# A change to a kernel

A Trainium2 kernel in raw Bass. Each change is traced through the code before it is run; then its result is given, and at the end why.

## The inputs

From the reference program:

~~~python
kernel_name = 'mk_adaln_d1_jaxref_r4_345ef3'
~~~

The reference program's inputs, by name, type and shape:

~~~text
L0_attn_x: float32 [16, 512, 256]
L0_attn_w_qkv: float32 [256, 768]
L0_attn_w_proj: float32 [256, 256]
L0_attn_b_proj: float32 [256]
L0_ffn_router_weight: float32 [16, 256]
L0_ffn_router_bias: float32 [16]
L0_ffn_w_gate: float32 [16, 128, 256]
L0_ffn_w_up: float32 [16, 128, 256]
L0_ffn_w_down: float32 [16, 256, 128]
L0_c: float32 [16, 256]
L0_wmod: float32 [256, 1536]
~~~

## The kernel

This version passes the check below. Parts that the changes do not touch are left out, as marked.

~~~python
from contextlib import ExitStack
import numpy as np
import concourse.bass as bass
from concourse import mybir
ALU = mybir.AluOpType
ACT = mybir.ActivationFunctionType
F32 = mybir.dt.float32
F32R = mybir.dt.float32r
BF16 = mybir.dt.bfloat16
AX_X = mybir.AxisListType.X
P = 128
BATCH, SEQ, DIM = 16, 512, 256
HEADS, HD = 16, 16
EXPERTS, INNER = 16, 128
GROUPS, TOP_GROUPS, TOP_K = 4, 2, 4
ROUTED_SCALE = 2.5
EPS = 1e-5
TILES = SEQ // P
KC = DIM // P
PAIRS = HEADS // 2
STRIP = 64
MROW = 48
OG = 4
SCALE = HD ** -0.5
NEG = -1e9
S_FILLS = 7
# ... lines 27 to 39 stand in the diff
    def at(self, b, k):
        return b * self.per + k
def wait(eng, signal, b, k):
    value = signal.at(b, k)
    if isinstance(value, int) and value <= 0:
        return
    eng.wait_ge(signal.sem, value)
def wait_apart(eng, signal, b, k, passed):
    wait(eng, signal, b, k)
    eng.sem_inc(passed.sem, 1)
def build(nc, x, wqkv, wproj, bproj, rw, rbias, wex, ct, wmod, cosq, sinq, tril_bias, ident, pick, out):
    with ExitStack() as ctx:
        def sb(name, shape, dt=F32):
            return ctx.enter_context(nc.sbuf_tensor(name, shape, dt))
# ... lines 54 to 60 left out
        w_part = [sb(n, [P, EXPERTS, EXPERT_W], F32R) for n in ("w_high", "w_low")]
# ... lines 62 to 64 left out
        idn = sb("idn", [P, P])
# ... lines 66 to 72 left out
        x_in = sb("x_in", [P, TILES, DIM])
        x1 = sb("x1", [P, TILES, DIM])
        x1_prev = sb("x1_prev", [P, TILES, DIM])
        h2_part = [sb(n, [P, KC, SEQ], F32R) for n in ("h2_high", "h2_low")]
# ... lines 77 to 80 left out
        OT = sb("OT", [P, HEADS // OG, SEQ])
# ... lines 82 to 88 left out
        cT = sb("cT", [2 * EXPERTS, SEQ], F32R)
# ... lines 90 to 92 left out
        mv = sb("mv", [P, TILES, 2])
        vare = sb("vare", [P, TILES])
# ... lines 95 to 101 stand in the diff
        QS, KS = stacks[:, 0], stacks[:, 1]
        flat = probs[:, :, :].rearrange("p a n -> p (a n)")
        h1T = flat[:, 0:KC * SEQ].rearrange("p (c n) -> p c n", c=KC)
        onT = flat[:, KC * SEQ:2 * KC * SEQ].rearrange("p (c n) -> p c n", c=KC)
        h2T = onT
        R = flat[:, 0:KC * SEQ].rearrange("p (i n) -> p i n", i=16)
        w_mod = [flat[:, 0:6 * DIM], OT[:, :, :].rearrange("p g n -> p (g n)")[:, 0:6 * DIM]]
        c_sb, c_e, c_d, c_r, c_s = (flat[:, 6 * DIM + i * 32:6 * DIM + i * 32 + 32] for i in range(5))
        gfin = flat[0:BATCH, 6 * DIM + 160:9 * DIM + 160].rearrange("p (t n) -> p t n", t=3)
        g16, sg16 = work[0:BATCH, 0, :], work[0:BATCH, 1, :]
        b16 = o_tok[0:BATCH, 0, :]
        stage = [t[:, :, :].rearrange("p t d -> p (t d)")[:, 0:EXPERT_W] for t in (x1, x1_prev)]
        ps_s = ps("ps_s", [P, 2, SEQ])
        ps_t = ps("ps_t", [P, 2, SEQ])
        ps_o = ps("ps_o", [P, SEQ])
# ... lines 117 to 119 left out
        gate_dram = nc.dram_tensor("gate_dram", (BATCH, 3, DIM), F32).ap()
# ... lines 121 to 123 left out
        expert_in = [signal(f"expert_in{i}", 0) for i in range(2)]
        w_high_done = signal("w_high_done", 0)
        w_low_done = signal("w_low_done", 0)
        setup_v = signal("setup_v", 0)
# ... lines 128 to 131 left out
        gates_out = signal("gates_out", 0)
# ... lines 133 to 153 left out
        exp_done = signal("exp_done", HEADS * T_FILLS)
# ... lines 155 to 158 left out
        h2_high = signal("h2_high", KC)
        h2_low = signal("h2_low", KC)
# ... lines 161 to 164 left out
        stack_ready = signal("stack_ready", 4 * TILES)
# ... lines 166 to 173 left out
        ln2 = signal("ln2", 4)
# ... lines 175 to 177 left out
        o_tok_ready = signal("o_tok_ready", TILES)
# ... lines 179 to 188 left out
        rstd2 = signal("rstd2", 1)
        out_ready = signal("out_ready", 2)
        ve_passed = signal("ve_passed", 0)
        po_passed = signal("po_passed", 0)
        LAST = BATCH - 1
        def every_batch(eng, first, middle, last):
            first(0)
            with eng.Fori(1, LAST) as b:
                middle(b)
# ... lines 198 to 204 stand in the diff
            def dram_x(b):
                return x[b].rearrange("(t p) d -> p t d", p=P)
            def gate_rows(b, lo, hi):
                src = gate_dram[b, lo:hi, :]
                return bass.AP(src.tensor, src.offset, [[0, P], [DIM, hi - lo], [1, DIM]]) if isinstance(b, int) \
                    else gate_dram[bass.ds(b, 1), lo:hi, :].broadcast_to([P, hi - lo, DIM])
            sp.dma_start(x_in[:], dram_x(0)).then_inc(x_loaded.sem, 16)
            sp.dma_start(c_sb, ct).then_inc(mod_in.sem, 16)
            for c in range(KC):
                sp.dma_start(w_mod[c], wmod[:, c, :]).then_inc(mod_in.sem, 16)
            sp.dma_start(b16, bproj.broadcast_to([BATCH, DIM])).then_inc(mod_in.sem, 16)
            sp.dma_start(idn[:], ident).then_inc(consts_in.sem, 16)
            sp.dma_start(cos_t[:], cosq).then_inc(consts_in.sem, 16)
            sp.dma_start(sin_t[:], sinq).then_inc(consts_in.sem, 16)
            sp.dma_start(mask[:], tril_bias).then_inc(consts_in.sem, 16)
            sp.dma_start(pick_f[:], pick).then_inc(consts_in.sem, 16)
            sp.dma_start(rb[:], rbias.broadcast_to([P, EXPERTS])).then_inc(consts_in.sem, 16)
# ... lines 222 to 236 stand in the diff
                wait(sp, stored, b - 1, 32)
                sp.dma_start(x1_prev[:], x1[:]).then_inc(prev_copied.sem, 16)
                wait(sp, y_ready, b - 1, 2)
                sp.dma_start(gate_b[:], gate_rows(b, 1, 2).rearrange("p o d -> p (o d)")).then_inc(gateb_loaded.sem, 16)
            def store(b):
                dst = out[b].rearrange("(t p) d -> p t d", p=P)
                for f in range(2):
                    wait(sp, out_ready, b, f + 1)
                    sp.dma_start(dst[:, 2 * f:2 * f + 2, :], x1_prev[:, 2 * f:2 * f + 2, :]).then_inc(stored.sem, 16)
            def batch(b, moe, more):
                if more:
                    wait(sp, h1_tr, b, KC)
                    wait(sp, h2_tr, b - 1, KC)
                    sp.dma_start(x_in[:], dram_x(b + 1)).then_inc(x_loaded.sem, 16)
# ... lines 251 to 256 stand in the diff
                sp.dma_start(gates[:, 1, :], gate_rows(b, 2, 3).rearrange("p o d -> p (o d)")).then_inc(gates_loaded.sem, 16)
                if moe:
                    store(b - 1)
            every_batch(sp, lambda b: batch(b, False, True), lambda b: batch(b, True, True),
# ... lines 261 to 263 left out
            sp.wait_ge(stored.sem, 32 * BATCH)
        @block.tensor
        def _(pe):
            mm = nc.tensor.matmul
            def fill_s(b, p, k):
# ... lines 269 to 346 left out
            def unit(b, u):
                gate(b, u)
                up(b, u)
                if u:
                    down(b, u - 1)
            def attention(b, moe):
                m = b - 1
                for p in range(PAIRS):
# ... lines 355 to 387 left out
                    if moe:
                        down(m, u[1] - 1)
# ... lines 390 to 398 stand in the diff
                for c in range(KC):
                    bank = ps_s[:, c, :]
                    for t in range(TILES):
                        ins = nc.tensor.transpose(bank[:, t * P:(t + 1) * P], x_in[:, t, c * P:(c + 1) * P], idn[:])
                    ins.then_inc(h1_tr.sem, 1)
            def qkv(b, t):
                if t == 0:
                    wait(pe, h1_ready, b, KC)
                wait(pe, roped, b, t)
                wait(pe, v_ready, b, t)
                hT = [h1T[:, c, t * P:(t + 1) * P] for c in range(KC)]
                for c in range(KC):
                    mm(ps_s[:, 0, :], hT[c], w_qkv[:, c, 0:2 * DIM], start=c == 0, stop=c == KC - 1)
                at = (t % 2) * DIM
# ... lines 413 to 424 stand in the diff
                    bank, src = ps_t[:, f % 2, :], (QS, KS)[k // 2]
                    for j in range(4):
                        p = 4 * (k % 2) + j
                        ins = nc.tensor.transpose(
                            bank[:, j * P:(j + 1) * P], src[:, 2 * p:2 * p + 2, :].rearrange("p h r -> p (h r)"), idn[:])
                    ins.then_inc(stack_tr.sem, 1)
# ... lines 431 to 443 stand in the diff
                    for c in range(KC):
                        at = (t % 2) * DIM + c * P
                        ins = nc.tensor.transpose(ps_o[:, at:at + P], o_tok[:, t, c * P:(c + 1) * P], idn[:])
                    if t % 2:
                        ins.then_inc(on_tr.sem, 1)
            def project(b, f):
                wait(pe, on_ready, b, f + 1)
                for t in (2 * f, 2 * f + 1):
                    for c in range(KC):
                        ins = mm(ps_o[:, (t % 2) * DIM:(t % 2 + 1) * DIM], onT[:, c, t * P:(t + 1) * P],
                                 w_proj[:, c, :], start=c == 0, stop=c == KC - 1)
                ins.then_inc(proj_done.sem, 1)
            def h2_transposes(b, c):
                if c == 0:
                    wait(pe, ln2, b, 4)
                wait(pe, h2_ready, b, c)
                for t in range(TILES):
                    ins = nc.tensor.transpose(ps_o[:, t * P:(t + 1) * P], x_in[:, t, c * P:(c + 1) * P], idn[:])
                ins.then_inc(h2_tr.sem, 1)
            def logits(b):
                wait(pe, h2_ready, b, KC)
                for t in range(TILES):
                    for c in range(KC):
                        ins = mm(ps_o[:, t * EXPERTS:(t + 1) * EXPERTS], h2T[:, c, t * P:(t + 1) * P],
                                 w_router[:, c, :], start=c == 0, stop=c == KC - 1)
                ins.then_inc(logits_done.sem, 1)
            def weight_transposes(b):
                wait(pe, router, b, ROUTER_STEPS)
                for t in range(TILES):
                    ins = nc.tensor.transpose(ps_o[0:2 * EXPERTS, t * P:(t + 1) * P], cs[:, t, :], idn[:])
                ins.then_inc(c_tr.sem, 1)
            def tail(b, moe, more):
                n, m = b + 1, b - 1
                def tail_unit(u):
                    if moe:
                        unit(m, UNITS - IN_TAIL + u)
                if more:
                    wait(pe, s_used, b, PAIRS * S_FILLS)
# ... lines 482 to 536 stand in the diff
            for i, (a, col) in enumerate([(1, 0), (1, 1), (0, 0), (0, 1), (4, 0), (4, 1), (3, 0), (3, 1)]):
                for c in range(KC):
# ... lines 539 to 542 left out
            for i, a in enumerate((2, 5)):
                for c in range(KC):
                    ins = mm(ps_o[0:BATCH, i * DIM:(i + 1) * DIM], scT[:, c, :], w_mod[c][:, a * DIM:(a + 1) * DIM],
                             start=c == 0, stop=c == KC - 1)
            ins.then_inc(setup_t.sem, 1)
            pe.wait_ge(consts_in.sem, 96)
            pe.wait_ge(weights_in.sem, 48)
# ... lines 550 to 556 stand in the diff
            pe.wait_ge(setup_v.sem, 11)
            def batch(b, moe, more):
# ... lines 559 to 566 left out
        def _(ac):
            def copy(dst, src):
                return nc.scalar.activation(dst, src, ACT.Copy)
            def exps(b, h, k):
                f = h * T_FILLS + k
# ... lines 572 to 577 stand in the diff
            def high(b, u):
                wait(ac, a_ready, b, u + 1)
                if u >= 2:
                    wait(ac, d_done, b, u - 1)
                else:
                    wait(ac, d_done, b - 1, UNITS)
                copy(a_part[0][:, u % 2, :], act[:, u % 2, :]).then_inc(a_high_done.sem, 1)
            def tanh(b, u):
                wait(ac, g_done, b, u + 1)
                if u >= 2:
                    wait(ac, a_low_done, b, u - 1)
                else:
                    wait(ac, a_low_done, b - 1, UNITS)
                nc.scalar.activation(act[:, u % 2, :], ps_g[:, 0:HALF], ACT.Tanh, scale=0.5).then_inc(tanh_done.sem, 1)
            def unit(b, u):
                if u:
                    high(b, u - 1)
                tanh(b, u)
            def o_out(b, g):
# ... lines 597 to 602 stand in the diff
                    u = after_pair(p)
# ... lines 604 to 609 stand in the diff
                        o_out(b, (2 * p - 1) // OG)
# ... lines 611 to 621 stand in the diff
                wait(ac, pv_done, b - 1, HEADS)
                for c in range(KC):
                    wait(ac, h1_tr, b, c + 1)
                    nc.scalar.activation(h1T[:, c, :], ps_s[:, c, :], ACT.Identity,
                                         scale=modA[:, c:c + 1], bias=modA[:, 2 + c:3 + c]).then_inc(h1_ready.sem, 1)
            def v_out(b, t):
                wait(ac, qkv_done, b, t + 1)
                wait(ac, pv_done, b - 1, HEADS)
                copy(V[:, t, :, 0:HD], ps_s[:, 1, (t % 2) * DIM:(t % 2 + 1) * DIM].rearrange("p (h d) -> p h d", d=HD))\
                    .then_inc(v_ready.sem, 1)
            def round_qk(b, t):
                wait(ac, rope_sum, b, t + 1)
                wait(ac, stack_tr, b, 4 * t)
                if t == 0:
                    wait(ac, o_tr, b - 1, TILES)
                src = work[:, 0, :].rearrange("p (s h d) -> p s h d", s=2, d=HD)
                for i, (dst, step) in enumerate(((QS, 2), (KS, 1))):
# ... lines 639 to 646 stand in the diff
                        wait(ac, t_filled, b - 1, HEADS * T_FILLS)
                    dst = (QT, KT)[k // 2][:, 4 * (k % 2):4 * (k % 2) + 4, t * P:(t + 1) * P]
                    copy(dst, ps_t[:, f % 2, :].rearrange("p (j n) -> p j n", j=4)).then_inc(stack_ready.sem, 1)
            def on_out(b, f):
                wait(ac, on_tr, b, f + 1)
                src = ps_o[:].rearrange("p (t c n) -> p c t n", t=2, c=KC)
                dst = onT[:, :, 2 * f * P:(2 * f + 2) * P].rearrange("p c (t n) -> p c t n", t=2)
                copy(dst, src).then_inc(on_ready.sem, 1)
            def h2_out(b, c):
                if c == 0:
                    wait(ac, mod_b, b, 1)
                    wait(ac, proj_done, b, 2)
                wait(ac, h2_tr, b, c + 1)
                nc.scalar.activation(h2T[:, c, :], ps_o[:], ACT.Identity,
                                     scale=modB[:, c:c + 1], bias=modB[:, 2 + c:3 + c]).then_inc(h2_ready.sem, 1)
# ... lines 662 to 666 left out
            def tail(b, moe, more):
                n, m = b + 1, b - 1
                def tail_high(u):
                    if moe:
                        high(m, UNITS - IN_TAIL + u)
                def tail_tanh(u):
                    if moe:
                        tanh(m, UNITS - IN_TAIL + u)
# ... lines 675 to 677 left out
                tail_tanh(0)
                tail_high(0)
                tail_tanh(1)
                if more:
                    v_out(n, 0)
# ... lines 683 to 736 stand in the diff
                copy(cT[:], ps_o[0:2 * EXPERTS, :]).then_inc(ct_ready.sem, 1)
            ac.wait_ge(mod_in.sem, 64)
            nc.scalar.activation(c_e, c_sb, ACT.Exp, scale=-1.0).then_inc(setup_a.sem, 1)
            ac.wait_ge(setup_p.sem, 5)
            ac.wait_ge(gates_out.sem, 16)
            h1_out(0)
# ... lines 743 to 752 stand in the diff
            every_batch(ac, lambda b: batch(b, False, True), lambda b: batch(b, True, True),
                        lambda b: batch(b, True, False))
            for u in range(UNITS):
                unit(LAST, u)
            high(LAST, UNITS - 1)
        @block.vector
        def _(ve):
            tt, ts, stt = nc.vector.tensor_tensor, nc.vector.tensor_scalar, nc.vector.scalar_tensor_tensor
            def row_max(b, p, k):
                f = p * S_FILLS + k
                wait_apart(ve, s_filled, b, f + 1, ve_passed)
                h = 2 * p + k // 3
                for qt, at in (((3, 0),), ((2, 0),), ((0, 0), (1, 2 * P)))[k % 3]:
                    n = (qt + 1) * P
                    ins = nc.vector.tensor_tensor_reduce(
                        out=ps_s[:, f % 2, at:at + n], in0=ps_s[:, f % 2, at:at + n], in1=mask[:, SEQ - n:SEQ], scale=1.0,
                        scalar=-3.0e38, op0=ALU.add, op1=ALU.max, accum_out=mmax[:, h, qt:qt + 1])
                ins.then_inc(s_used.sem, 1)
            def maxima(b, p):
                wait(ve, s_used, b, p * S_FILLS + 6)
                wait(ve, s_filled, b, p * S_FILLS)
                src = mmax[:, 2 * p:2 * p + 2, :]
                dst = mt[:, :, :].rearrange("p t (h r) -> p h t r", h=2)
                high, low = dst[:, :, :, MROW:MROW + 1], dst[:, :, :, MROW + 1:MROW + 2]
                src = src.unsqueeze(3)
# ... lines 778 to 802 left out
            def unit(b, u):
                gate_tanh(b, u)
                weigh(b, u)
                gate_up(b, u)
# ... lines 807 to 815 left out
            def norm(b, src, dst, sig, rs, first):
                if first:
# ... lines 818 to 825 left out
                    ts(vare[:], mv[:, :, 1], EPS, None, ALU.add).then_inc(sig.sem, 1)
                else:
                    wait(ve, rs, b, 1)
                    for t in range(TILES):
                        ins = ts(dst[:, t, :], src[:, t, :], mv[:, t, 0:1], rstd[:, t:t + 1], ALU.subtract, ALU.mult)
                    ins.then_inc(sig.sem, 1)
            def norm1(b, first):
                if first:
# ... lines 834 to 839 stand in the diff
                    if p + 1 < PAIRS:
                        for k in ks:
                            row_max(b, p + 1, k)
                for p in range(PAIRS):
                    u = after_pair(p)
# ... lines 845 to 850 stand in the diff
                    reds(4)
# ... lines 852 to 856 left out
                    if moe:
# ... lines 858 to 868 stand in the diff
                        norm1(b + 1, False)
# ... lines 870 to 875 left out
            def first_scores(b, k0):
                for k in range(k0, S_FILLS - 1):
                    row_max(b, 0, k)
                maxima(b, 0)
                maxima_in(b, 0)
# ... lines 881 to 883 left out
                return mods[:, bass.ds(b, 1), lo:lo + 4].rearrange("p o n -> p (o n)")
            def o_token(b, t):
                wait(ve, o_tr, b, t + 1)
                wait(ve, on_tr, b - 1, 2)
                src = ps_o[:].rearrange("p (h r) -> p h r", r=32)
                nc.vector.reciprocal(lin[:, t % 2, :].unsqueeze(2), src[:, :, HD:HD + 1]).then_inc(linv.sem, 1)
                wait(ve, linv, b, t + 1)
                tt(o_tok[:, t, :].rearrange("p (h d) -> p h d", d=HD), src[:, :, 0:HD],
                   lin[:, t % 2, :].unsqueeze(2).broadcast_to([P, HEADS, HD]), ALU.mult).then_inc(o_tok_ready.sem, 1)
            def rope(b, t):
                wait(ve, qkv_done, b, t + 1)
                wait(ve, low_ready, b, t)
                wait(ve, rounded, b, 2 * t)
                wait(ve, rope_sum, b, t)
                src = ps_s[:, 0, :].rearrange("p (h s d) -> p h s d", s=2, d=HD // 2)
                c = work[:, 1, :].rearrange("p (h s d) -> p h s d", s=2, d=HD // 2)
                full = [P, 2 * HEADS, 2, HD // 2]
                tt(work[:, 0, :].rearrange("p (g d) -> p g d", d=HD // 2),
                   ps_s[:, 0, :].rearrange("p (g d) -> p g d", d=HD // 2),
                   cos_t[:, t:t + 1, :].broadcast_to([P, 4 * HEADS, HD // 2]), ALU.mult)
                tt(c, src[:, :, ::-1, :], sin_t[:, t:t + 1, :, :].broadcast_to(full), ALU.mult).then_inc(roped.sem, 1)
            def low_qk(b, t):
                wait(ve, rounded, b, 2 * t + 2)
                src = work[:, 0, :].rearrange("p (s h d) -> p s h d", s=2, d=HD)
                tt(QS[:, :, HD:2 * HD].bitcast(F32R), src[:, 0], QS[:, :, 0:HD], ALU.subtract)
                tt(KS[:, :, 2 * HD:3 * HD].bitcast(F32R), src[:, 1], KS[:, :, 0:HD], ALU.subtract)\
                    .then_inc(low_ready.sem, 1)
            def residual(b, f):
# ... lines 912 to 916 left out
                tt(view, view, gates[:, 1:2, :].broadcast_to([P, 2, DIM]), ALU.add).then_inc(xg_add.sem, 1)
# ... lines 918 to 920 left out
                tt(t1, ps_o[:].rearrange("p (t d) -> p t d", t=2), gates[:, 0:1, :].broadcast_to([P, 2, DIM]),
                   ALU.mult).then_inc(ga_mul.sem, 1)
# ... lines 923 to 932 stand in the diff
                    k[0] += 1
                    ins.then_inc(router.sem, 1)
                    then(ve, router, b, k[0])
                G = GROUPS
                r = [R[:, i, :] for i in range(16)]
                te = lambda i: R[:, i, :].rearrange("p (t e) -> p t e", t=TILES)
# ... lines 939 to 956 left out
                elif part == 1:
# ... lines 958 to 971 left out
                    ts(pen, chosen, -1.0, -NEG, ALU.add, ALU.mult)
                    step(tt(r[4].rearrange("p (x o) -> p x o", o=G), r[3].rearrange("p (x o) -> p x o", o=G), four4(chosen), ALU.mult))
                    step(tt(r[5].rearrange("p (x o) -> p x o", o=G), r[4].rearrange("p (x o) -> p x o", o=G), four4(pen), ALU.add), lambda *a: wait_apart(*a, ve_passed))
                    for t in range(TILES):
# ... lines 976 to 999 stand in the diff
            def tail(b, moe, more):
                n, m = b + 1, b - 1
                def units(*us):
                    if moe:
                        for u in us:
# ... lines 1005 to 1058 stand in the diff
            ve.wait_ge(setup_v.sem, 1)
            nc.vector.reciprocal(c_r, c_d).then_inc(setup_v.sem, 1)
            ve.wait_ge(setup_v.sem, 2)
            tt(c_s, c_r, c_sb, ALU.mult).then_inc(setup_v.sem, 1)
            ve.wait_ge(setup_t.sem, 1)
            src = ps_u[:, 0:8 * BATCH].rearrange("p (i b) -> p b i", i=8)
# ... lines 1065 to 1070 left out
            ts(g16, g16, -1.0, None, ALU.add).then_inc(setup_v.sem, 1)
            ts(sg16, ps_o[0:BATCH, :], -1.0, None, ALU.mult).then_inc(setup_v.sem, 1)
            ve.wait_ge(setup_v.sem, 7)
            stt(out=sg16, in0=sg16, scalar=0.25, in1=ps_o[0:BATCH, :], op0=ALU.max, op1=ALU.max).then_inc(setup_v.sem, 1)
            ve.wait_ge(setup_v.sem, 8)
            tt(gfin[:, 0:2, :].rearrange("p t n -> p (t n)"), g16, sg16, ALU.mult).then_inc(setup_v.sem, 1)
            ve.wait_ge(setup_v.sem, 9)
            tt(gfin[:, 2, :], gfin[:, 0, :], b16, ALU.mult).then_inc(setup_v.sem, 1)
# ... lines 1079 to 1085 stand in the diff
            norm1(0, False)
            nc.vector.tensor_copy(modA[:], mods[:, 0, 0:4]).then_inc(mod_a.sem, 1)
            for t in range(TILES):
# ... lines 1089 to 1098 stand in the diff
            every_batch(ve, lambda b: batch(b, False, True), lambda b: batch(b, True, True),
                        lambda b: batch(b, True, False))
            for u in range(UNITS):
                unit(LAST, u)
            scaled(LAST, 1)
        @block.gpsimd
        def _(po):
# ... lines 1106 to 1120 left out
            def low(b, u):
                wait(po, a_high_done, b, u + 1)
                po.tensor_tensor(a_part[1][:, u % 2, :], act[:, u % 2, :], a_part[0][:, u % 2, :].bitcast(F32),
                                 ALU.subtract).then_inc(a_low_done.sem, 1)
                if u == EXPERTS:
                    add_stream(b, 0)
            def add_stream(b, f):
                if f == 0:
                    wait(po, prev_copied, b, 16)
# ... lines 1130 to 1135 stand in the diff
                po.memset(KS[:, :, MROW:MROW + 2], 1.0).then_inc(consts_set.sem, 1)
                po.memset(KS[:, :, MROW + 2:STRIP], 0.0).then_inc(consts_set.sem, 1)
            def attention(b, moe, more):
                m = b - 1
                for p in range(PAIRS):
                    u = after_pair(p)
                    if moe and u[0]:
                        low(m, u[0] - 1)
                    mask_probs(b, 2 * p)
# ... lines 1145 to 1153 stand in the diff
                n, m = b + 1, b - 1
                def lows(*us):
                    if moe:
                        for u in us:
                            low(m, UNITS - IN_TAIL + u)
# ... lines 1159 to 1178 stand in the diff
            po.memset(mt[:], 0.0).then_inc(setup_p.sem, 1)
            po.memset(half[:], -0.5).then_inc(setup_p.sem, 1)
            po.memset(before[:], 1.0).then_inc(setup_p.sem, 1)
            po.wait_ge(setup_p.sem, 4)
# ... lines 1183 to 1238 left out
~~~

## The check

Each version is built for the chip and then run in the instruction-level simulator with its race detector on. The run must end, and the outputs must be finite and agree with the reference within bounds. A version can fail by a data race, a semaphore race, a deadlock, NaN or inf, wrong values, a read of memory that it has not written, or a refusal by the build. The simulator fills memory that was never written with NaN and refuses most reads of bytes that still belong to an earlier tile.

## Change 1, to the kernel above

~~~diff
--- before.py
+++ after.py
@@ -27,13 +27,13 @@
 T_FILLS = 3
 KT_AT = {0: 0, 1: SEQ, 3: SEQ + 3 * P, 2: 2 * SEQ}
 PROBS = 2 * SEQ + 2 * P
-ROUTER_AT = (0, 7, 15, 23, 33)
+ROUTER_AT = (0, 7, 15, 20, 25)
 ROUTER_STEPS = ROUTER_AT[-1]
 EXPERT_W = 2 * KC * INNER + DIM
 PRODUCTS = ((0, 0), (0, 1), (1, 0))
 HALF = SEQ // 2
 UNITS = 2 * EXPERTS
-IN_TAIL = 14
+IN_TAIL = 16
 class Signal:
     def __init__(self, sem, per):
         self.sem, self.per = sem, per
@@ -95,7 +95,7 @@
         rstd = sb("rstd", [P, TILES])
         lin = sb("lin", [P, 2, HEADS])
         before = sb("before", [P, TILES * GROUPS * GROUPS])
-        pfx = sb("pfx", [P, 2, TILES, 8 + EXPERTS])
+        top4 = sb("top4", [P, TILES, 8])
         m8 = sb("m8", [P, TILES, 8])
         cs = sb("cs", [P, TILES, 2 * EXPERTS])
         stacks = OT[:, :, :].rearrange("p g n -> p (g n)").rearrange("p (s h r) -> p s h r", s=2, r=STRIP)
@@ -198,7 +198,7 @@
             last(LAST)
         block = ctx.enter_context(nc.Block())
         def after_pair(p):
-            return list(range(9 * p // 4, 9 * (p + 1) // 4))
+            return [2 * p, 2 * p + 1]
         assert [u for p in range(PAIRS) for u in after_pair(p)] == list(range(UNITS - IN_TAIL))
         @block.sync
         def _(sp):
@@ -222,15 +222,15 @@
             sp.dma_start(w_qkv[:], wqkv).then_inc(weights_in.sem, 16)
             sp.dma_start(w_proj[:], wproj).then_inc(weights_in.sem, 16)
             sp.dma_start(w_router[:], rw).then_inc(weights_in.sem, 16)
-            for e in range(EXPERTS):
-                if e >= 2:
-                    sp.wait_ge(w_low_done.sem, e - 1)
-                sp.dma_start(stage[e % 2], wex[:, e, :]).then_inc(expert_in[e % 2].sem, 16)
-                if e == 1:
-                    sp.wait_ge(setup_v.sem, 10)
-                    sp.dma_start(gate_dram, gfin).then_inc(gates_out.sem, 16)
-            sp.wait_ge(gates_out.sem, 16)
-            sp.wait_ge(w_low_done.sem, EXPERTS)
+            sp.wait_ge(setup_v.sem, 10)
+            sp.dma_start(gate_dram, gfin).then_inc(gates_out.sem, 16)
+            def experts_weights():
+                for e in range(EXPERTS):
+                    if e >= 2:
+                        sp.wait_ge(w_low_done.sem, e - 1)
+                    sp.dma_start(stage[e % 2], wex[:, e, :]).then_inc(expert_in[e % 2].sem, 16)
+                sp.wait_ge(gates_out.sem, 16)
+                sp.wait_ge(w_low_done.sem, EXPERTS)
             def set_aside(b):
                 wait(sp, x1_ready, b, 2)
                 wait(sp, ln2, b, 4)
@@ -251,6 +251,8 @@
                 if moe:
                     set_aside(b - 1)
                     wait(sp, prev_copied, b - 1, 16)
+                else:
+                    experts_weights()
                 sp.dma_start(x1[:], dram_x(b)).then_inc(xres_loaded.sem, 16)
                 wait(sp, x1_ready, b - 1, 2)
                 sp.dma_start(gates[:, 0, :], gate_rows(b, 0, 1).rearrange("p o d -> p (o d)")).then_inc(gates_loaded.sem, 16)
@@ -390,9 +392,6 @@
                     if more:
                         fill_s(b, p + 1, 6)
                     values(b, h0)
-                    if moe:
-                        for v in u[2:]:
-                            unit(m, v)
                 values(b, HEADS - 1)
             def h1_transposes(b):
                 wait(pe, ln1, b, 4)
@@ -413,12 +412,13 @@
                 for c in range(KC):
                     ins = mm(ps_s[:, 1, at:at + DIM], hT[c], w_qkv[:, c, 2 * DIM:3 * DIM], start=c == 0, stop=c == KC - 1)
                 ins.then_inc(qkv_done.sem, 1)
-            def stack(b, t):
+            def stack(b, t, half_):
                 wait(pe, rounded, b, 2 * t + 2)
                 wait(pe, low_ready, b, t + 1)
                 if t == 0:
                     wait(pe, consts_set, b, 3)
-                for k in range(4):
+                    wait(pe, o_tok_ready, b - 1, TILES)
+                for k in (2 * half_, 2 * half_ + 1):
                     f = 4 * t + k
                     if f >= 2:
                         wait(pe, stack_ready, b, f - 1)
@@ -431,13 +431,14 @@
             def o_transposes(b, t):
                 if t == 0:
                     wait(pe, ot_ready, b, HEADS // OG)
-                if t:
-                    wait(pe, o_tok_ready, b, t)
+                    wait(pe, exp_done, b, HEADS * T_FILLS)
+                if t >= 2:
+                    wait(pe, o_tok_ready, b, t - 1)
                 for g in range(HEADS // OG):
-                    ins = nc.tensor.transpose(ps_o[:, g * P:(g + 1) * P], OT[:, g, t * P:(t + 1) * P], idn[:])
+                    ins = nc.tensor.transpose(ps_t[:, t % 2, g * P:(g + 1) * P], OT[:, g, t * P:(t + 1) * P], idn[:])
                 ins.then_inc(o_tr.sem, 1)
             def on_transposes(b, f):
-                wait(pe, o_tok_ready, b, TILES)
+                wait(pe, o_tok_ready, b, 2 * f + 2)
                 if f:
                     wait(pe, ga_mul, b, 1)
                 for t in (2 * f, 2 * f + 1):
@@ -482,55 +483,69 @@
                     h1_transposes(n)
                 tail_unit(0)
                 o_transposes(b, 0)
+                o_transposes(b, 1)
                 if more:
                     qkv(n, 0)
                 tail_unit(1)
-                o_transposes(b, 1)
+                o_transposes(b, 2)
+                o_transposes(b, 3)
                 tail_unit(2)
-                o_transposes(b, 2)
-                tail_unit(3)
-                o_transposes(b, 3)
                 if more:
                     qkv(n, 1)
                 on_transposes(b, 0)
+                tail_unit(3)
+                project(b, 0)
+                if more:
+                    stack(n, 0, 0)
                 tail_unit(4)
-                project(b, 0)
-                if more:
-                    wait(pe, exp_done, b, HEADS * T_FILLS)
-                    stack(n, 0)
+                if more:
+                    stack(n, 0, 1)
+                on_transposes(b, 1)
                 tail_unit(5)
-                on_transposes(b, 1)
+                project(b, 1)
+                if more:
+                    qkv(n, 2)
                 tail_unit(6)
-                project(b, 1)
-                if more:
-                    qkv(n, 2)
+                if more:
+                    stack(n, 1, 0)
                 tail_unit(7)
                 if more:
-                    stack(n, 1)
+                    stack(n, 1, 1)
+                    qkv(n, 3)
                 tail_unit(8)
+                h2_transposes(b, 0)
+                if more:
+                    stack(n, 2, 0)
                 tail_unit(9)
-                h2_transposes(b, 0)
-                if more:
-                    qkv(n, 3)
+                if more:
+                    stack(n, 2, 1)
+                h2_transposes(b, 1)
+                logits(b)
                 tail_unit(10)
-                h2_transposes(b, 1)
-                if more:
-                    stack(n, 2)
+                if more:
+                    stack(n, 3, 0)
                 tail_unit(11)
-                logits(b)
+                if more:
+                    stack(n, 3, 1)
                 tail_unit(12)
                 tail_unit(13)
+                tail_unit(14)
+                if more:
+                    wait(pe, stack_ready, n, 4 * TILES)
+                    fill_s(n, 0, 0)
+                    fill_s(n, 0, 1)
+                tail_unit(15)
+                if more:
+                    fill_s(n, 0, 2)
+                    fill_s(n, 0, 3)
+                weight_transposes(b)
+                if more:
+                    fill_s(n, 0, 4)
                 if moe:
                     down(m, UNITS - 1)
                 if more:
-                    stack(n, 3)
-                    wait(pe, stack_ready, n, 4 * TILES)
-                    for k in range(5):
-                        fill_s(n, 0, k)
-                weight_transposes(b)
-                if more:
-                    for k in range(5, S_FILLS):
-                        fill_s(n, 0, k)
+                    fill_s(n, 0, 5)
+                    fill_s(n, 0, 6)
             pe.wait_ge(mod_in.sem, 64)
             pe.wait_ge(setup_v.sem, 3)
             scT = c_s.rearrange("p (c b) -> p c b", c=KC)
@@ -550,7 +565,8 @@
             h1_transposes(0)
             for t in range(TILES):
                 qkv(0, t)
-                stack(0, t)
+                stack(0, t, 0)
+                stack(0, t, 1)
             wait(pe, stack_ready, 0, 4 * TILES)
             for k in range(S_FILLS):
                 fill_s(0, 0, k)
@@ -572,6 +588,8 @@
                 wait(ac, t_filled, b, f + 1)
                 if k == 0:
                     wait(ac, pv_done, b, h - 1)
+                if f == 0:
+                    wait(ac, h2_low, b - 1, KC)
                 at, n = ((0, SEQ), (SEQ, SEQ), (2 * SEQ, 2 * P))[k]
                 nc.scalar.activation(probs[:, h % 2, at:at + n], ps_t[:, f % 2, 0:n], ACT.Exp, scale=SCALE)\
                     .then_inc(exp_done.sem, 1)
@@ -597,6 +615,9 @@
                 wait(ac, pv_done, b, OG * (g + 1))
                 wait(ac, stack_tr, b, 4 * TILES)
                 copy(OT[:, g, :], ps_o[:]).then_inc(ot_ready.sem, 1)
+            def split_weights(e):
+                ac.wait_ge(expert_in[e % 2].sem, 16 * (e // 2 + 1))
+                copy(w_part[0][:, e, :], stage[e % 2]).then_inc(w_high_done.sem, 1)
             def attention(b, moe):
                 m = b - 1
                 for p in range(PAIRS):
@@ -604,6 +625,8 @@
                     exps(b, 2 * p, 0)
                     if moe:
                         unit(m, u[0])
+                    else:
+                        split_weights(u[0])
                     exps(b, 2 * p, 1)
                     exps(b, 2 * p, 2)
                     if p and (2 * p - 1) % OG == OG - 1:
@@ -611,11 +634,10 @@
                     exps(b, 2 * p + 1, 0)
                     if moe:
                         unit(m, u[1])
+                    else:
+                        split_weights(u[1])
                     exps(b, 2 * p + 1, 1)
                     exps(b, 2 * p + 1, 2)
-                    if moe:
-                        for v in u[2:]:
-                            unit(m, v)
                 o_out(b, HEADS // OG - 1)
             def h1_out(b):
                 wait(ac, mod_a, b, 1)
@@ -639,8 +661,8 @@
                     view = dst[:, :, 0:MROW].rearrange("p h (s d) -> p s h d", d=HD)[:, 0:step + 1:step]
                     nc.scalar.activation(view.bitcast(F32R), src[:, i:i + 1].broadcast_to([P, 2, HEADS, HD]), ACT.Copy)\
                         .then_inc(rounded.sem, 1)
-            def stack_out(b, t):
-                for k in range(4):
+            def stack_out(b, t, half_):
+                for k in (2 * half_, 2 * half_ + 1):
                     f = 4 * t + k
                     wait(ac, stack_tr, b, f + 1)
                     if t == 0 and k == 0:
@@ -683,54 +705,62 @@
                 tail_high(1)
                 tail_tanh(2)
                 tail_high(2)
+                on_out(b, 0)
                 tail_tanh(3)
+                if more:
+                    v_out(n, 1)
+                    round_qk(n, 0)
                 tail_high(3)
-                on_out(b, 0)
+                if more:
+                    stack_out(n, 0, 0)
                 tail_tanh(4)
                 if more:
-                    round_qk(n, 0)
+                    stack_out(n, 0, 1)
                 tail_high(4)
-                if more:
-                    v_out(n, 1)
-                    stack_out(n, 0)
+                on_out(b, 1)
                 tail_tanh(5)
+                if more:
+                    round_qk(n, 1)
                 tail_high(5)
-                on_out(b, 1)
                 tail_tanh(6)
                 if more:
-                    round_qk(n, 1)
+                    v_out(n, 2)
                 tail_high(6)
+                if more:
+                    stack_out(n, 1, 0)
                 tail_tanh(7)
+                if more:
+                    stack_out(n, 1, 1)
                 tail_high(7)
-                if more:
-                    v_out(n, 2)
-                    stack_out(n, 1)
                 tail_tanh(8)
+                if more:
+                    v_out(n, 3)
+                    round_qk(n, 2)
                 tail_high(8)
+                h2_out(b, 0)
+                if more:
+                    stack_out(n, 2, 0)
                 tail_tanh(9)
                 if more:
-                    round_qk(n, 2)
+                    stack_out(n, 2, 1)
+                h2_out(b, 1)
                 tail_high(9)
-                h2_out(b, 0)
-                tail_tanh(10)
-                tail_high(10)
-                h2_out(b, 1)
-                if more:
-                    v_out(n, 3)
-                    stack_out(n, 2)
-                tail_tanh(11)
-                tail_high(11)
                 wait(ac, logits_done, b, 1)
                 nc.scalar.activation(R[:, 15, :], ps_o[:, 0:TILES * EXPERTS], ACT.Exp, scale=-1.0)\
                     .then_inc(rexp_done.sem, 1)
-                tail_tanh(12)
+                tail_tanh(10)
                 if more:
                     round_qk(n, 3)
-                tail_high(12)
-                tail_tanh(13)
-                tail_high(13)
-                if more:
-                    stack_out(n, 3)
+                tail_high(10)
+                if more:
+                    stack_out(n, 3, 0)
+                tail_tanh(11)
+                if more:
+                    stack_out(n, 3, 1)
+                for u in range(12, IN_TAIL):
+                    tail_high(u - 1)
+                    tail_tanh(u)
+                tail_high(IN_TAIL - 1)
                 h2_round(b)
                 wait(ac, c_tr, b, 1)
                 wait(ac, g_done, b - 1, UNITS)
@@ -743,10 +773,8 @@
             for t in range(TILES):
                 v_out(0, t)
                 round_qk(0, t)
-                stack_out(0, t)
-            for e in range(EXPERTS):
-                ac.wait_ge(expert_in[e % 2].sem, 16 * (e // 2 + 1))
-                copy(w_part[0][:, e, :], stage[e % 2]).then_inc(w_high_done.sem, 1)
+                stack_out(0, t, 0)
+                stack_out(0, t, 1)
             def batch(b, moe, more):
                 attention(b, moe)
                 tail(b, moe, more)
@@ -834,6 +862,10 @@
                     wait(ve, x_loaded, b, 16)
                     wait(ve, rstd2, b - 2, 1)
                 norm(b, x_in, x_in, ln1, rstd1, first)
+            def split_weights(e):
+                ve.wait_ge(w_high_done.sem, e + 1)
+                tt(w_part[1][:, e, :], stage[e % 2], w_part[0][:, e, :].bitcast(F32), ALU.subtract)\
+                    .then_inc(w_low_done.sem, 1)
             def attention(b, moe, more):
                 m = b - 1
                 def reds(*ks):
@@ -845,6 +877,8 @@
                     reds(0, 1)
                     if moe:
                         gate_tanh(m, u[0])
+                    else:
+                        split_weights(u[0])
                     reds(2, 3)
                     if moe:
                         weigh(m, u[0])
@@ -858,11 +892,10 @@
                         gate_tanh(m, u[1])
                         weigh(m, u[1])
                         gate_up(m, u[1])
+                    else:
+                        split_weights(u[1])
                     if p + 1 < PAIRS:
                         maxima_in(b, p + 1)
-                    if moe:
-                        for v in u[2:]:
-                            unit(m, v)
                     if more and p == 2:
                         norm1(b + 1, True)
                     if more and p == 4:
@@ -923,10 +956,6 @@
                 wait(ve, ga_mul, b, f + 1)
                 wait(ve, xg_add, b, f + 1)
                 tt(view, view, t1, ALU.add).then_inc(x1_ready.sem, 1)
-            def h2_rest(b, c):
-                wait(ve, h2_high, b, c + 1)
-                tt(h2_part[1][:, c, :], h2T[:, c, :], h2_part[0][:, c, :].bitcast(F32), ALU.subtract)\
-                    .then_inc(h2_low.sem, 1)
             def route(b, part):
                 k = [ROUTER_AT[part]]
                 def step(ins, then=wait):
@@ -976,24 +1005,19 @@
                         ins = nc.vector.max(m8[:, t, :], r[5][:, t * EXPERTS:(t + 1) * EXPERTS])
                     step(ins)
                 elif part == 2:
-                    th = m8[:, :, TOP_K - 1:TOP_K].broadcast_to([P, TILES, EXPERTS])
-                    body = lambda i: pfx[:, i, :, 8:8 + EXPERTS]
-                    tt(te(6), te(5), th, ALU.is_gt)
-                    step(tt(body(0), te(5), th, ALU.is_equal))
-                    step(nc.vector.reduce_sum(r[13][:, 0:TILES].unsqueeze(2), te(6), AX_X))
-                    step(nc.vector.tensor_copy(te(8), body(0)))
-                    for i, s in enumerate((1, 2, 4, 8)):
-                        step(tt(body((i + 1) % 2), body(i % 2), pfx[:, i % 2, :, 8 - s:8 - s + EXPERTS], ALU.add))
-                    step(tt(te(9), body(0), r[13][:, 0:TILES].unsqueeze(2).broadcast_to([P, TILES, EXPERTS]), ALU.add))
-                else:
-                    step(stt(out=r[10], in0=r[9], scalar=float(TOP_K), in1=r[8], op0=ALU.is_le, op1=ALU.mult))
-                    step(tt(r[11], r[10], r[6], ALU.add))
+                    step(nc.vector.tensor_copy(top4[:, :, 0:TOP_K], m8[:, :, 0:TOP_K]),
+                         lambda *a: wait_apart(*a, ve_passed))
+                    for t in range(TILES):
+                        ins = nc.vector.match_replace(r[6][:, t * EXPERTS:(t + 1) * EXPERTS], top4[:, t, :],
+                                                      r[5][:, t * EXPERTS:(t + 1) * EXPERTS], NEG)
+                    step(ins)
+                    step(tt(r[11], r[6], r[5], ALU.not_equal))
                     step(tt(r[14], r[11], r[2], ALU.mult))
                     step(nc.vector.reduce_sum(r[13][:, 4:8].unsqueeze(2), te(14), AX_X))
-                    step(ts(r[13][:, 8:12], r[13][:, 4:8], 1e-20, None, ALU.add))
+                else:
+                    step(ts(r[13][:, 8:12], r[13][:, 4:8], 1e-20, 2 / ROUTED_SCALE, ALU.add, ALU.mult))
                     step(nc.vector.reciprocal(r[13][:, 12:16], r[13][:, 8:12]))
-                    step(ts(r[13][:, 16:20], r[13][:, 12:16], ROUTED_SCALE / 2, None, ALU.mult))
-                    step(tt(te(15), te(14), r[13][:, 16:20].unsqueeze(2).broadcast_to([P, TILES, EXPERTS]), ALU.mult))
+                    step(tt(te(15), te(14), r[13][:, 12:16].unsqueeze(2).broadcast_to([P, TILES, EXPERTS]), ALU.mult))
                     step(nc.vector.tensor_copy(cs[:, :, 0:EXPERTS].bitcast(F32R), te(15)))
                     step(tt(cs[:, :, EXPERTS:2 * EXPERTS].bitcast(F32R), te(15), cs[:, :, 0:EXPERTS], ALU.subtract))
                 assert k[0] == ROUTER_AT[part + 1], k[0]
@@ -1005,54 +1029,51 @@
                             unit(m, UNITS - IN_TAIL + u)
                 units(0)
                 o_token(b, 0)
+                o_token(b, 1)
                 units(1)
-                o_token(b, 1)
+                o_token(b, 2)
+                o_token(b, 3)
                 if more:
                     rope(n, 0)
-                units(2)
-                o_token(b, 2)
-                units(3)
-                o_token(b, 3)
-                units(4)
+                units(2, 3)
                 if more:
                     low_qk(n, 0)
                     rope(n, 1)
                 residual(b, 0)
-                units(5, 6)
+                units(4, 5)
                 if more:
                     low_qk(n, 1)
                 residual(b, 1)
                 wait(ve, x1_ready, b, 2)
+                units(6)
+                norm(b, x1, x_in, ln2, rstd2, True)
+                if more:
+                    rope(n, 2)
                 units(7)
-                norm(b, x1, x_in, ln2, rstd2, True)
-                if more:
-                    rope(n, 2)
+                norm(b, x1, x_in, ln2, rstd2, False)
                 units(8)
-                norm(b, x1, x_in, ln2, rstd2, False)
-                units(9)
                 if more:
                     low_qk(n, 2)
-                units(10)
-                if more:
                     rope(n, 3)
+                units(9, 10)
+                if more:
+                    low_qk(n, 3)
+                route(b, 0)
                 units(11)
-                route(b, 0)
+                route(b, 1)
                 units(12)
-                if more:
-                    low_qk(n, 3)
-                route(b, 1)
+                route(b, 2)
                 units(13)
-                route(b, 2)
-                if more:
-                    for k in range(3):
-                        row_max(n, 0, k)
-                h2_rest(b, 0)
-                h2_rest(b, 1)
+                route(b, 3)
+                units(14)
+                if more:
+                    row_max(n, 0, 0)
+                    row_max(n, 0, 1)
+                units(15)
+                if more:
+                    first_scores(n, 2)
                 if moe:
                     scaled(m, 1)
-                route(b, 3)
-                if more:
-                    first_scores(n, 3)
             nc.vector.memset(ps_o[:], 0.0).then_inc(o_cleared.sem, 1)
             ve.wait_ge(setup_a.sem, 1)
             ts(c_d, c_e, 1.0, None, ALU.add).then_inc(setup_v.sem, 1)
@@ -1079,7 +1100,7 @@
             ve.wait_ge(consts_in.sem, 96)
             ve.wait_ge(setup_v.sem, 10)
             nc.vector.tensor_copy(pick_r[:], pick_f[:]).then_inc(setup_v.sem, 1)
-            nc.vector.memset(pfx[:], 0.0).then_inc(setup_v.sem, 1)
+            nc.vector.memset(top4[:], NEG).then_inc(setup_v.sem, 1)
             ve.wait_ge(setup_v.sem, 12)
             ve.wait_ge(setup_p.sem, 5)
             norm1(0, True)
@@ -1089,10 +1110,6 @@
                 rope(0, t)
                 low_qk(0, t)
             first_scores(0, 0)
-            for e in range(EXPERTS):
-                ve.wait_ge(w_high_done.sem, e + 1)
-                tt(w_part[1][:, e, :], stage[e % 2], w_part[0][:, e, :].bitcast(F32), ALU.subtract)\
-                    .then_inc(w_low_done.sem, 1)
             def batch(b, moe, more):
                 attention(b, moe, more)
                 tail(b, moe, more)
@@ -1130,6 +1147,10 @@
                 wait(po, y_ready, b, f + 1)
                 x_ = x1_prev[:, 2 * f:2 * f + 2, :].rearrange("p t d -> p (t d)")
                 po.tensor_tensor(x_, x_, y_sb[:], ALU.add).then_inc(out_ready.sem, 1)
+            def h2_rest(b, c):
+                wait(po, h2_high, b, c + 1)
+                po.tensor_tensor(h2_part[1][:, c, :], h2T[:, c, :], h2_part[0][:, c, :].bitcast(F32), ALU.subtract)\
+                    .then_inc(h2_low.sem, 1)
             def stack_constants(b):
                 wait_apart(po, o_tr, b - 1, TILES, po_passed)
                 po.memset(QS[:, :, MROW:STRIP], 0.0).then_inc(consts_set.sem, 1)
@@ -1145,9 +1166,6 @@
                     if moe:
                         low(m, u[1] - 1)
                     mask_probs(b, 2 * p + 1)
-                    if moe:
-                        for v in u[2:]:
-                            low(m, v - 1)
                     if more and p == 3:
                         inv_std(b + 1, ln1, rstd1)
             def tail(b, moe, more):
@@ -1159,20 +1177,22 @@
                 lows(-1, 0, 1)
                 if more:
                     rope_add(n, 0)
-                lows(2, 3)
+                lows(2)
                 if more:
                     stack_constants(n)
-                lows(4)
+                lows(3)
                 if more:
                     rope_add(n, 1)
-                lows(5, 6, 7)
+                lows(4, 5, 6)
                 inv_std(b, ln2, rstd2)
                 if more:
                     rope_add(n, 2)
-                lows(8, 9, 10)
+                lows(7, 8)
                 if more:
                     rope_add(n, 3)
-                lows(11, 12, 13)
+                lows(*range(9, IN_TAIL))
+                h2_rest(b, 0)
+                h2_rest(b, 1)
                 if moe:
                     add_stream(m, 1)
             po.memset(V[:, :, :, HD:HD + 1], 1.0).then_inc(setup_p.sem, 1)
~~~

### Trace

1. The hunks, in order:
 - Constants: `ROUTER_AT` becomes (0, 7, 15, 20, 25), `IN_TAIL` 16; `pfx` becomes `top4` [P, 4, 8].
 - `after_pair` gives two units per pair.
 - SP: the expert loads move into `experts_weights()` in batch 0; `gate_dram` is stored earlier.
 - PE: `stack` is split in halves; `o_transposes` writes `ps_t[:, t % 2]` instead of `ps_o`; `on_transposes` waits for `2 * f + 2`; the tail is reordered.
 - ACT: `exps` waits on `h2_low`; `split_weights` joins attention; `stack_out` is halved; the tail is reordered.
 - VE: `split_weights` is added, `h2_rest` leaves, the router uses `match_replace`, the tail is reordered.
 - Pool: `h2_rest` arrives and the `lows` are regrouped.

2. Units. 8 pairs × 2 = 16 = `UNITS - IN_TAIL` = 32 - 16, so the assert holds. PE calls `tail_unit` 0 to 15. VE runs 0, 1, (2, 3), (4, 5), 6, 7, 8, (9, 10), 11 to 15. Pool runs -1, 0, 1, 2, 3, 4 to 6, 7, 8, 9 to 15. ACT reaches `tail_high(15)`. All sixteen occur once on each engine. The place where `scaled(m, 0)` is called lies in left-out lines and is not judged.

3. Expert weights. In batch 0, SP loads e = 0 and 1, then waits `w_low_done` ≥ e - 1 for each later one. ACT splits 2p and 2p + 1 in pair p; VE follows on `w_high_done` ≥ e + 1. Does SP block something that ACT or VE need for this? The next `x_in` load comes before it and needs only `h1_tr(0)`, which setup gives. The `x1` load follows `sp.wait_ge(w_low_done.sem, EXPERTS)`, so `stage[0]`, an alias of `x1`, is free by then. The residual waits for that load, which carries the order on towards later consumers of the weights. No cycle shows.

4. `gate_dram`. SP waits `setup_v` ≥ 10, and the tenth increment is the write of `gfin[:, 2]`. ACT still waits `gates_out` ≥ 16 before `h1_out(0)` overwrites the alias. SP also waits for it before reading any gate rows. The order stands.

5. Router. Part 2 has steps copy, replace, compare, product, sum: 15 + 5 = 20. Part 3 has scale, reciprocal, product, copy, subtract: 20 + 5 = 25. The asserts hold. Do the four `NEG` fillers in `top4` select anything? `pen` is (0 - 1) × 1e9 = -1e9 for groups left out, and 1e9 is exact in fp32. Replacing -1e9 by `NEG` changes nothing, so `not_equal` marks only the top four. The scale 1 / (sum × 0.8) is 1.25 / sum, equal to the old `ROUTED_SCALE / 2`. `top4` is filled by the memset under `setup_v` before its first read, and columns 0 to 3 by the copy.

6. `h2_rest` on Pool reads and writes SBUF only, so the bar in the Trainium skill's PSUM page, which keeps that engine from PSUM, does not touch it. Its late read of `h2T`, an alias of `probs`, is closed by `wait(ac, h2_low, b - 1, KC)` before the first exponent of the next batch.

7. `R` aliases `h1T`. PE issues `qkv(n, 3)` before `logits(b)`, and the skill states that matmuls complete in program order. ACT's write of `R[:, 15]` waits `logits_done`. VE's `route(b, 0)` follows `low_qk(n, 3)`, hence `qkv_done(n, 4)`. This holds for batches with a successor; in the last there is no `qkv` to protect.

8. The moved transposes. The producer is now `nc.tensor.transpose(ps_t[:, t % 2, g * P:(g + 1) * P], OT[...], idn[:])`. `wait(pe, exp_done, b, HEADS * T_FILLS)` frees both `ps_t` banks from the exponents. For t = 2, `o_tok_ready` ≥ 1 is meant to free bank 0; for t = 3, ≥ 2 frees bank 1. Who reads the result?

9. The reader is `o_token`, printed in the kernel and inside no hunk: `src = ps_o[:].rearrange("p (h r) -> p h r", r=32)`. It still reads `ps_o`. After the change nothing reads the transposed attention from `ps_t`, and nothing writes it to `ps_o`. Batch 0, t = 0: VE waits `o_tr` ≥ 1, which comes after `ot_ready` ≥ 4. `ps_o` then still holds the last head group's product, copied by `copy(OT[:, g, :], ps_o[:])`. Its partitions are (head in group, 32 rows) and its columns tokens, the opposite of what `o_token` expects.

10. Are those values finite after the reciprocal? Each head takes 32 partitions: rows 0 to 15 are outputs and row 16 the denominator, from the column of `V` set to 1.0. Rows 17 to 31 carry no data. `nc.vector.memset(ps_o[:], 0.0)` cleared them, and the shown setup matmuls into `ps_o` cover only partitions 0 to 15. The values matmul is left out, but whether it leaves those rows alone or multiplies zero padding, they are zero in batch 0. `nc.vector.reciprocal(lin..., src[:, :, HD:HD + 1])` on, say, partition 20 therefore takes 1 / 0 = inf. The following `tt` multiplies `src` = 0 by inf, giving NaN in `o_tok`. Output rows 0 to 15 would in any case be divided by a neighbouring token's value.

11. Does the NaN reach the output? `on_transposes` transposes the tokens; `project`, the residual and the store follow. Nothing masks it, and the NaN rows are whole tokens in `x1`.

12. Does a race come first? `on_transposes(b, 0)` writes `ps_o` after only `o_tok_ready` ≥ 2, while `o_token(b, 2)` and `(b, 3)` now read `ps_o`. In batch 0, `qkv(n, 1)` precedes it on PE and waits `roped` ≥ 1. VE issues `rope(n, 0)` after `o_token(b, 3)`, and its queue is strict FIFO, so the two are held apart there. In the last batch `more` is false and that wait is gone, so a real conflict in the `ps_o` bank is open. It is met fifteen batches later.

13. Weighing: the stale `ps_o` read is certain on every schedule and acts in the first tail; the last-batch conflict is later. Finite wrong values would need nonzero rows 17 to 31, against the clear. The forecast is inf from the reciprocal and NaN in `o_tok` of batch 0, with the race in the last batch as the next candidate.

Verdict before the run: it produces NaN or inf (chance of passing: 3 in 100).

### Result

The version produced NaN or inf.

~~~text
NonfiniteError: lin has 15360 nonfinite elements, 46.875%
~~~

## Trying a fix

Step 9 found the fault, and step 10 its arithmetic: rows 17 to 31 are 15 of 32, the message's 46.875% of nonfinite `lin`. The reader `o_token` must take the bank that `o_transposes` writes, `ps_t[:, t % 2, :]`; the waits on `o_tok_ready` already guard those banks.

~~~diff
--- before.py
+++ after.py
@@ -919,5 +919,5 @@
                 wait(ve, o_tr, b, t + 1)
                 wait(ve, on_tr, b - 1, 2)
-                src = ps_o[:].rearrange("p (h r) -> p h r", r=32)
+                src = ps_t[:, t % 2, :].rearrange("p (h r) -> p h r", r=32)
                 nc.vector.reciprocal(lin[:, t % 2, :].unsqueeze(2), src[:, :, HD:HD + 1]).then_inc(linv.sem, 1)
                 wait(ve, linv, b, t + 1)
~~~

Column 16 of each head's 32 columns is again its denominator, so `lin` is finite. Tiles 2 and 3 wait for the first two reads of their banks, and `stack(n, 0, 0)` waits for all four. `ps_o` loses this reader, which also closes the conflict of step 12 in the last batch. What remains is an ordering fault in the long reordered tail, partly in left-out lines, that the early stop hid; a pass is more likely. Chance of passing: 82 in 100.

The patched version passed the check.

The pass confirms that the nonfinite values came from the stale read, and that no other fault in the reordered tail fails the check; the patched version was not run on a chip. The patch cures the fault and gives up nothing of the change: the transposes keep both banks of `ps_t`. No other printed place needs mending. The conflict of step 12 was never reported, so its closing rests on the code.

## Why change 1 failed

The rule comes from the code: a reader must follow the data when its producer moves. `o_tr` counts the transposes, whichever buffer they write, so the wait in `o_token` passes although the buffer read there holds something else. In the first kernel `o_transposes` wrote `ps_o`, so producer and reader agreed. A chip (not run) would be harmed too, since the code itself normalises the wrong data.

The trace in hindsight. The forecast was right. Step 9 decided it, by following the moved write to a reader outside every hunk, and step 10 turned the stale layout into inf on the rows without data.

The reported share fits step 10, as it would if rows 17 to 31 are zero; the message does not name the rows, and the values matmul that fills `ps_o` is left out. Only the share is explained: 15360 is 46.875% of 32768 elements, while `lin` as printed holds 128 × 2 × 16 = 4096. The NaN in `o_tok` of steps 10 and 11 was not reached, as the run stopped at `lin`. The last-batch conflict of step 12 was not reached either; the patched version lacks that pair, because `o_token` no longer reads `ps_o`. The place of `scaled(m, 0)` in step 2 stayed on left-out lines. Step 4 names the wrong writer: `h1_out(0)` writes columns 0 to 1023 of `flat`, and `gfin` lies in columns 1696 to 2463. The exponents of head 1 are what overwrites it, and they follow the `gates_out` wait on ACT as well, so the order that step 4 finds still stands.

To carry over. When a change moves a producer's output to another buffer, find each reader of that output, including those outside the diff, and check that it reads the new place. A semaphore that still counts correctly does not show that the data is there.
